# Recurrent-loop scheduling rework: placement of body turns and candidate seeds, regrouped vector-engine waits and padding memsets, and an extra idle matmul per step

A Trainium2 kernel in raw Bass, reviewed for correctness before it was run.

## The reference

~~~python
import numpy as np
import jax
import jax.numpy as jnp
def _softmax(x, axis=-1):
    return jax.nn.softmax(x, axis=axis)
def _gelu(x):
    return jax.nn.gelu(x, approximate=True)
def _silu(x):
    return jax.nn.silu(x)
def _sigmoid(x):
    return jax.nn.sigmoid(x)
def _layernorm(x, axis=-1, eps=1e-05):
    m = jnp.mean(x, axis=axis, keepdims=True)
    v = jnp.var(x, axis=axis, keepdims=True)
    return (x - m) / jnp.sqrt(v + eps)
def _scatter_add(tgt, idx, src, axis=0):
    return tgt.at[idx].add(src)
def _segment_sum(src, seg, n):
    return jax.ops.segment_sum(src, seg, n)
kernel_name = 'mk_cond_resid_d2_seqx_r4_eb20ec'
def setup_inputs(seed: int=0):
    np.random.seed(seed)
    _w = jnp.asarray
    def _rec_inputs():
        import jax
        import jax.numpy as jnp
        _rk = jax.random.key(seed)
        x = -0.0001538 + 1 * jax.random.normal(jax.random.fold_in(_rk, 1), (2, 1024, 256), jnp.float32)
        _lenS = 1024 - jax.random.randint(jax.random.fold_in(_rk, 7), (2,), 0, max(1, 1024 // 4) + 1, jnp.int32)
        _lenS2 = 1024 - jax.random.randint(jax.random.fold_in(_rk, 8), (2,), 0, max(1, 1024 // 4) + 1, jnp.int32)
        cond_1024 = 0.00782532 + 1.00527 * jax.random.normal(jax.random.fold_in(_rk, 11), (2, 256), jnp.float32)
        return (x, cond_1024)
    x, cond_1024 = _rec_inputs()
    def _L0_cond_setup():
        import jax, jax.numpy as jnp
        import numpy as np
        NUM_EXPERTS = 4
        TOP_K = 2
        key = jax.random.key(seed)
        ks = jax.random.split(key, 16)
        B, L, D, E, H = (8, 192, 256, NUM_EXPERTS, 1024)
        s = 0.02
        return {'context_c': jax.random.normal(ks[0], (B, L, D), jnp.float32), 'time_cond': jax.random.normal(ks[1], (B, D), jnp.float32), 'gate_w': jax.random.normal(ks[2], (3 * D, E), jnp.float32) * s, 'gate_b': jnp.zeros((E,), jnp.float32), 'time_w': jax.random.normal(ks[3], (D, 2 * E), jnp.float32) * s, 'time_b': jnp.zeros((2 * E,), jnp.float32), 'ew1': jax.random.normal(ks[4], (E, D, H), jnp.float32) * s, 'eb1': jnp.zeros((E, H), jnp.float32), 'ew2': jax.random.normal(ks[5], (E, H, D), jnp.float32) * s, 'eb2': jnp.zeros((E, D), jnp.float32), 'sw1': jax.random.normal(ks[6], (D, H), jnp.float32) * s, 'sb1': jnp.zeros((H,), jnp.float32), 'sw2': jax.random.normal(ks[7], (H, D), jnp.float32) * s, 'sb2': jnp.zeros((D,), jnp.float32)}
    _L0_cond_all = _L0_cond_setup()
    _L0_cond_in = {k: v for k, v in _L0_cond_all.items() if k in ('gate_w', 'gate_b', 'time_w', 'time_b', 'ew1', 'eb1', 'ew2', 'eb2', 'sw1', 'sb1', 'sw2', 'sb2')}
    del _L0_cond_all
    def _L1_cond_setup():
        import jax, jax.numpy as jnp
        import numpy as np
        B, T, D_IN, V_IN, E = (64, 128, 256, 256, 256)
        key = jax.random.key(seed)
        ks = jax.random.split(key, 16)
        s = 0.01
        return {'video': jax.random.normal(ks[0], (B, V_IN), jnp.float32), 'seq': jax.random.normal(ks[1], (B, T, D_IN), jnp.float32), 'W_z': jax.random.normal(ks[2], (D_IN, E), jnp.float32) * s, 'U_z': jax.random.normal(ks[3], (E, E), jnp.float32) * s, 'C_z': jax.random.normal(ks[4], (V_IN, E), jnp.float32) * s, 'b_z': jnp.zeros((E,), jnp.float32), 'W_r': jax.random.normal(ks[5], (D_IN, E), jnp.float32) * s, 'U_r': jax.random.normal(ks[6], (E, E), jnp.float32) * s, 'C_r': jax.random.normal(ks[7], (V_IN, E), jnp.float32) * s, 'b_r': jnp.zeros((E,), jnp.float32), 'W': jax.random.normal(ks[8], (D_IN, E), jnp.float32) * s, 'U': jax.random.normal(ks[9], (E, E), jnp.float32) * s, 'C': jax.random.normal(ks[10], (V_IN, E), jnp.float32) * s, 'b': jnp.zeros((E,), jnp.float32)}
    _L1_cond_all = _L1_cond_setup()
    _L1_cond_in = {k: v for k, v in _L1_cond_all.items() if k in ('W_z', 'U_z', 'C_z', 'b_z', 'W_r', 'U_r', 'C_r', 'b_r', 'W', 'U', 'C', 'b')}
    del _L1_cond_all
    return {'x': x, 'cond_1024': cond_1024, 'L0_cond_gate_w': _L0_cond_in['gate_w'], 'L0_cond_gate_b': _L0_cond_in['gate_b'], 'L0_cond_time_w': _L0_cond_in['time_w'], 'L0_cond_time_b': _L0_cond_in['time_b'], 'L0_cond_ew1': _L0_cond_in['ew1'], 'L0_cond_eb1': _L0_cond_in['eb1'], 'L0_cond_ew2': _L0_cond_in['ew2'], 'L0_cond_eb2': _L0_cond_in['eb2'], 'L0_cond_sw1': _L0_cond_in['sw1'], 'L0_cond_sb1': _L0_cond_in['sb1'], 'L0_cond_sw2': _L0_cond_in['sw2'], 'L0_cond_sb2': _L0_cond_in['sb2'], 'L1_cond_W_z': _L1_cond_in['W_z'], 'L1_cond_U_z': _L1_cond_in['U_z'], 'L1_cond_C_z': _L1_cond_in['C_z'], 'L1_cond_b_z': _L1_cond_in['b_z'], 'L1_cond_W_r': _L1_cond_in['W_r'], 'L1_cond_U_r': _L1_cond_in['U_r'], 'L1_cond_C_r': _L1_cond_in['C_r'], 'L1_cond_b_r': _L1_cond_in['b_r'], 'L1_cond_W': _L1_cond_in['W'], 'L1_cond_U': _L1_cond_in['U'], 'L1_cond_C': _L1_cond_in['C'], 'L1_cond_b': _L1_cond_in['b']}
def reference(x, cond_1024, L0_cond_gate_w, L0_cond_gate_b, L0_cond_time_w, L0_cond_time_b, L0_cond_ew1, L0_cond_eb1, L0_cond_ew2, L0_cond_eb2, L0_cond_sw1, L0_cond_sb1, L0_cond_sw2, L0_cond_sb2, L1_cond_W_z, L1_cond_U_z, L1_cond_C_z, L1_cond_b_z, L1_cond_W_r, L1_cond_U_r, L1_cond_C_r, L1_cond_b_r, L1_cond_W, L1_cond_U, L1_cond_C, L1_cond_b):
    import jax
    import jax.numpy as jnp
    def _L0_cond_ref(context_c, time_cond, gate_w, gate_b, time_w, time_b, ew1, eb1, ew2, eb2, sw1, sb1, sw2, sb2):
        import jax, jax.numpy as jnp
        import numpy as np
        NUM_EXPERTS = 4
        TOP_K = 2
        B, L, D = context_c.shape
        E, K = (NUM_EXPERTS, TOP_K)
        L_head = L_wrist = L // 3
        head = context_c[:, :L_head]
        wrist = context_c[:, L_head:L_head + L_wrist]
        proprio = context_c[:, L_head + L_wrist:]
        full_agg = context_c.mean(axis=1)
        hp_agg = jnp.concatenate([head, proprio], axis=1).mean(axis=1)
        wp_agg = jnp.concatenate([wrist, proprio], axis=1).mean(axis=1)
        gate_in = jnp.concatenate([full_agg, hp_agg, wp_agg], axis=-1)
        gate_logits = gate_in @ gate_w + gate_b
        mod = jax.nn.silu(time_cond) @ time_w + time_b
        scale, shift = jnp.split(mod, 2, axis=-1)
        gate_logits = gate_logits * (1.0 + scale) + shift
        gate_scores = jax.nn.softmax(gate_logits, axis=-1)
        topk_w, topk_i = jax.lax.top_k(gate_scores, K)
        topk_w = topk_w / (topk_w.sum(axis=-1, keepdims=True) + 1e-08)
        onehot = (topk_i[..., None] == jnp.arange(E)[None, None, :]).astype(context_c.dtype)
        w_be = jnp.sum(topk_w[..., None] * onehot, axis=1)
        mask = np.ones((E, L), dtype=np.float32)
        mask[1, L_head:L_head + L_wrist] = 0.0
        mask[2, :L_head] = 0.0
        mask = jnp.asarray(mask)
        out = jnp.zeros_like(context_c)
        for e in range(E):
            h = jax.nn.gelu(context_c @ ew1[e] + eb1[e], approximate=True)
            y = h @ ew2[e] + eb2[e]
            out = out + w_be[:, e][:, None, None] * mask[e][None, :, None] * y
        shared = jax.nn.gelu(context_c @ sw1 + sb1, approximate=True) @ sw2 + sb2
        return out + shared
    def _L1_cond_ref(video, seq, W_z, U_z, C_z, b_z, W_r, U_r, C_r, b_r, W, U, C, b):
        import jax, jax.numpy as jnp
        import numpy as np
        B, T, D_IN, V_IN, E = (64, 128, 256, 256, 256)
        vz = video @ C_z + b_z
        vr = video @ C_r + b_r
        vh = video @ C + b
        xz = jnp.einsum('btd,de->bte', seq, W_z)
        xr = jnp.einsum('btd,de->bte', seq, W_r)
        xh = jnp.einsum('btd,de->bte', seq, W)
        def step(h, xs):
            xzt, xrt, xht = xs
            z = jax.nn.sigmoid(xzt + h @ U_z + vz)
            r = jax.nn.sigmoid(xrt + h @ U_r + vr)
            hh = jnp.tanh(xht + r * h @ U + vh)
            h_new = (1.0 - z) * h + z * hh
            return (h_new, h_new)
        h0 = jnp.zeros((seq.shape[0], U.shape[0]), seq.dtype)
        xs = (jnp.swapaxes(xz, 0, 1), jnp.swapaxes(xr, 0, 1), jnp.swapaxes(xh, 0, 1))
        _, out_t = jax.lax.scan(step, h0, xs)
        return jnp.swapaxes(out_t, 0, 1)
    x = x + _L0_cond_ref(x, cond_1024, L0_cond_gate_w, L0_cond_gate_b, L0_cond_time_w, L0_cond_time_b, L0_cond_ew1, L0_cond_eb1, L0_cond_ew2, L0_cond_eb2, L0_cond_sw1, L0_cond_sb1, L0_cond_sw2, L0_cond_sb2)
    x = x + _L1_cond_ref(cond_1024, x, L1_cond_W_z, L1_cond_U_z, L1_cond_C_z, L1_cond_b_z, L1_cond_W_r, L1_cond_U_r, L1_cond_C_r, L1_cond_b_r, L1_cond_W, L1_cond_U, L1_cond_C, L1_cond_b)
    return x
_drawn_inputs = setup_inputs
def setup_inputs(seed=0):
    import zlib
    import numpy as np
    out = dict(_drawn_inputs(seed))
    spreads = {'L0_cond_gate_b': (0.0, 2.0),
     'L0_cond_time_b': (0.0, 0.8),
     'L0_cond_eb1': (0.0, 0.371),
     'L0_cond_eb2': (0.0, 0.1),
     'L0_cond_sb1': (0.0, 0.1),
     'L0_cond_sb2': (0.0, 0.1),
     'L1_cond_b_z': (0.0, 2.0),
     'L1_cond_b_r': (0.0, 2.0),
     'L1_cond_b': (0.0, 0.1)}
    factors = {'L0_cond_gate_w': 64.0,
     'L1_cond_W_z': 7.171,
     'L1_cond_U_z': 43.974,
     'L1_cond_C_z': 8.0,
     'L1_cond_W_r': 23.462,
     'L1_cond_U_r': 64.0,
     'L1_cond_C_r': 27.024,
     'L1_cond_U': 4.077,
     'L0_cond_time_w': 5.751}
    for name, (base, spread) in spreads.items():
        noise = np.random.default_rng([zlib.crc32(name.encode()), seed]).standard_normal(out[name].shape)
        drawn = base * np.exp(spread * noise) if base else spread * noise
        out[name] = jnp.asarray(drawn.astype(out[name].dtype))
    for name, factor in factors.items():
        out[name] = (out[name] * factor).astype(out[name].dtype)
    return out
~~~

## The kernel before

This version passed the check below.

Parts that the change does not touch are left out, as marked.

~~~python
from contextlib import ExitStack
import numpy as np
import concourse.bass as bass
from concourse import mybir
ALU = mybir.AluOpType
ACT = mybir.ActivationFunctionType
AX = mybir.AxisListType
F32 = mybir.dt.float32
F16 = mybir.dt.float16
BF16 = mybir.dt.bfloat16
I32 = mybir.dt.int32
P = 128
GATES = 3
R, Z, C = range(GATES)
GAIN = 2.0 ** 12
FP16_MAX = 65504.0
TOKENS = 64
STEPS = 16
TILES_HELD = 12
FIRST_LAG = 10
LAG = 3
RANK = 512
FILL = 40
H_FILL = 20
IDLE_FILL = (256, 384)
IDLE_AT = 128
def moe_gru_kernel(nc, x, cond, gate_w, gate_b, time_w, time_b, ew1, eb1, ew2, eb2, sw1, sb1, sw2, sb2,
                   w_z, u_z, c_z, b_z, w_r, u_r, c_r, b_r, w_h, u_h, c_h, b_h, branch_mask, out):
    B, T, D = x.shape
    E, _, H = ew1.shape
    BR = E + 1
    KC = D // P
    CT = TOKENS
    CH = T // CT
    COLS = CT * B
    REGION = KC * COLS
    HT = H // P
    SC = STEPS * B
    ST = KC * B
    BODIES = CT // STEPS
    XT = T // P
    THIRD = T // 3
    assert KC == 2 and B == 2 and D == 2 * P and 2 * REGION == RANK and E == 4
    w_in = [w_r, w_z, w_h]
    u_in = [u_r, u_z, u_h]
    c_in = [c_r, c_z, c_h]
    b_in = [b_r, b_z, b_h]
    MASKED = {1: (THIRD, 2 * THIRD), 2: (0, THIRD)}
    def token_ranges(c, e):
        lo, hi = MASKED.get(e, (0, 0))
        cuts = sorted({0, CT, *(min(max(v - c * CT, 0), CT) for v in (lo, hi))})
        return [(a, b, not lo <= c * CT + a < hi) for a, b in zip(cuts, cuts[1:])]
    FIRST_BRANCHES = [e for e in (0, 1, 3, 4, 2) if any(on for *_, on in token_ranges(0, e))]
    TILES = [[(e, j) for e in (FIRST_BRANCHES if c == 0 else range(BR)) for j in range(HT)] for c in range(CH)]
    TILE0 = [sum(map(len, TILES[:c])) for c in range(CH + 1)]
    SCALED = {}
    for c in range(CH):
        n_scaled = 0 if c < 2 else SCALED[TILE0[c] - 1]
        for i, (e, j) in enumerate(TILES[c]):
            n_scaled += e < E
            SCALED[TILE0[c] + i] = n_scaled
    UP, DOWN, BIAS, TURN, PROJECT, IDLE = "up", "down", "bias", "turn", "project", "idle"
    SIDE = {(t, w): [] for t in range(CT) for w in range(2)}
    TURNS = [(t, 1) for t in range(1, CT, STEPS)]
    for slot in TURNS:
        SIDE[slot].append((TURN, 0, 0))
    units = []
    for i in range(BR * HT + LAG):
        if i < BR * HT:
            units += [(UP, i, 0), *([(IDLE, i, 0)] if i < LAG else []), (UP, i, 1)]
        if i == LAG:
            units += [(BIAS, 0, 0), (BIAS, 0, 1)]
        if i >= LAG:
            units += [(DOWN, i - LAG, 0), (DOWN, i - LAG, 1)]
    for t in range(CT):
        for w in range(2):
            while units and len(SIDE[t, w]) < 1 + w:
                SIDE[t, w].append(units.pop(0))
                DOWN_STEP = t
    assert not units
    GELU_STEP = {}
    for (t, w), some in SIDE.items():
        for kind, i, k in some:
            if kind == UP and k == 1:
                GELU_STEP.setdefault(t + w, []).append(i)
    RESIDUAL_STEP = DOWN_STEP + 1
    projections = {w: [(g, m, k) for g in ((C,), (R, Z))[w] for m in range(KC) for k in range(KC)] for w in range(2)}
    for t in range(RESIDUAL_STEP + 1, CT):
        for w in range(2):
            while projections[w] and len(SIDE[t, w]) < 1 + w:
                SIDE[t, w].append((PROJECT, *projections[w].pop(0)))
    assert not any(projections.values())
    SEEDS = {(24, 0): (C, 0), (26, 0): (C, 1), (24, 1): (R, 0), (26, 1): (R, 1), (28, 1): (Z, 0), (30, 1): (Z, 1)}
    ROW_B1, ROW_BG, ROW_COND = 0, BR * HT, BR * HT + GATES * KC
    ROWS = ROW_COND + B * KC
    ctx = ExitStack()
    with ctx:
        def sb(name, shape, dt=F32):
            return ctx.enter_context(nc.sbuf_tensor(name, shape, dt))
        def pb(name):
            return ctx.enter_context(nc.psum_tensor(name, [P, RANK], F32))
        def sem(name):
            return ctx.enter_context(nc.semaphore(name))
        x_rows = sb("x_rows", [P, XT, B, D])
        feat = sb("feat", [P, KC, T * B])
        expert_w = sb("expert_w", [P, BR, B])
        nothing = sb("nothing", [P, B])
        branch_rows = sb("branch_rows", [P, T * B])
        branch_w = sb("branch_w", [BR, B])
        mask_rows = sb("mask_rows", [BR, T])
        bias2_rows = sb("bias2_rows", [P, D])
        up_w = sb("up_w", [P, BR, KC, H])
        down_w = sb("down_w", [P, BR, HT, D])
        hidden = sb("hidden", [P, TILES_HELD, COLS])
        small_rows = sb("small_rows", [P, P])
        small_cols = sb("small_cols", [P, ROWS])
        wx = sb("wx", [P, GATES, KC, D])
        uf = sb("uf", [P, GATES, KC, D])
        cf = sb("cf", [P, GATES, KC, D])
        u_high = sb("u_high", [P, GATES, KC, D], F16)
        u_mid = sb("u_mid", [P, GATES, KC, D], F16)
        gate_bias = sb("gate_bias", [P, GATES, KC, B])
        out_feat = sb("out_feat", [P, 2, KC, SC])
        out_rows = sb("out_rows", [SC, 2, D])
        ident = sb("ident", [P, P])
        ident16 = sb("ident16", [P, P], BF16)
        ones = sb("ones", [P, P])
        gate_w_sb = sb("gate_w_sb", [P, 3, KC, E])
        time_w_sb = sb("time_w_sb", [P, KC, 2 * E])
        bias_row = sb("bias_row", [1, 3 * E])
        umax = sb("umax", [P, 1])
        table_probe = sb("table_probe", [P, 1])
        uall = sb("uall", [P, 1])
        w_scale = sb("w_scale", [P, 1])
        h_unscale = sb("h_unscale", [P, 1])
        half_s = sb("half_s", [P, ST])
        seg_part = sb("seg_part", [P, KC * B, 8])
        agg = sb("agg", [P, 3, KC, B])
        cond_tanh = sb("cond_tanh", [P, B * KC])
        cond_silu = sb("cond_silu", [P, B * KC])
        modul = sb("modul", [B, 2 * E])
        logit = sb("logit", [B, E])
        small = sb("small", [B, 8])
        score = sb("score", [B, E])
        above = sb("above", [B, E, E])
        equal = sb("equal", [B, E, E])
        before = sb("before", [B, E, E])
        rank = sb("rank", [B, E])
        picked = sb("picked", [B, BR])
        spread = sb("spread", [B, BR, B])
        keep_warm = sb("keep_warm", [P, RANK], BF16)
        h_cur = sb("h_cur", [P, H_FILL // B, 2 * ST])
        h_two = sb("h_two", [P, 1 + H_FILL // B, ST], F16)
        z_sum = sb("z_sum", [P, ST])
        h_high16, h_low = h_two[:, 0, :], h_two[:, 1:, :]
        p_cur = sb("p_cur", [P, KC, FILL])
        p_low = sb("p_low", [P, KC, FILL], F16)
        blend = sb("blend", [P, 2 * ST])
        half_h = sb("half_h", [P, ST])
        h_bits = h_cur[:, :, :].bitcast(BF16)
        p_bits = p_cur[:, :, :].bitcast(BF16)
        h_now = h_cur[:, 0, 1:2 * ST:2]
        h_high = h_bits[:, 0, 3:4 * ST:4]
        gate_ps = [pb("r_ps"), pb("z_ps"), pb("c_ps")]
        rc_tanh_ps = pb("rc_tanh_ps")
        z_tanh_ps = pb("z_tanh_ps")
        up_ps = [pb("up0_ps"), pb("up1_ps")]
        y_ps = pb("y_ps")
        turn_ps = [rc_tanh_ps, z_tanh_ps]
        tanh_r, tanh_z = rc_tanh_ps[:, 0:ST], z_tanh_ps[:, 0:ST]
# ... lines 171 to 173 left out
        rows_ps = z_tanh_ps[0:SC, 128:128 + D]
        gain = lambda g: 2.0 * GAIN if g == C else GAIN
        gate_v = [g[:, :].rearrange("p (r m t b) -> p r m t b", r=2, m=KC, b=B) for g in gate_ps]
        x_in = [sem(f"x_in{i}") for i in range(XT // 2)]
# ... lines 178 to 183 left out
        down_in = [sem(f"down_in{e}") for e in range(BR)]
        warm_made = sem("warm_made")
        ident_made = sem("ident_made")
        pool_chain = sem("pool_chain")
# ... lines 188 to 219 left out
        preact = sem("preact")
        z_summed = sem("z_summed")
        act_done = sem("act_done")
        part_ready = sem("part_ready")
        blended = sem("blended")
        body_added = sem("body_added")
        turned = sem("turned")
        turned_copied = sem("turned_copied")
        out_written = [sem(f"out_written{i}") for i in range(2)]
        PARTS_STEP = 6
        P_HIGH, P_LOW, Z_CLEAR, H_HIGH, H_LOW, H_HIGH16 = 1, 2, 3, 4, 5, 6
        BLEND_STEP = 3
        block = ctx.enter_context(nc.Block())
        def scale_tile(engine, c, n, e, done):
            some = token_ranges(c, e)
            for a, b, on in some:
                cols = hidden[:, n % TILES_HELD, a * B:b * B].rearrange("p (t b) -> p t b", b=B)
# ... lines 237 to 240 left out
        def _(sp):
            for i in range(XT // 2):
                for b in range(B):
                    sp.dma_start(x_rows[:, 2 * i:2 * i + 2, b, :],
                                 x[b, 2 * i * P:(2 * i + 2) * P, :].rearrange("(c p) d -> p c d", p=P)
                                 ).then_inc(x_in[i], 16)
            def load_mats(to, some, done):
                for g in range(GATES):
                    sp.dma_start(to[:, g, :, :], some[g].rearrange("(k p) n -> p k n", p=P)).then_inc(done, 16)
            def load_up(e):
                w1 = ew1[e, :, :] if e < E else sw1
# ... lines 252 to 275 left out
            for i in range(2):
                sp.wait_ge(out_written[i], CH * BODIES // 2 * B * 16)
        @block.gpsimd
        def _(pool):
# ... lines 280 to 284 left out
            pool.wait_ge(ident_made, 2)
            pool.tensor_copy(ident16[:, :], ident[:, :]).then_inc(ident_made, 1)
            pool.memset(bias2_rows[:, :], 0.0).then_inc(rows_cleared, 1)
            pool.memset(branch_rows[:, :], 0.0).then_inc(rows_cleared, 1)
            pool.wait_ge(umax_local, 1)
            pool.partition_all_reduce(uall[:, :], umax[:, :], P,
                                      bass.bass_isa.ReduceOp.max).then_inc(umax_shared, 1)
            pool.wait_ge(expert_w_made, 1)
            for c in range(1, CH):
# ... lines 294 to 299 left out
        def _(act):
# ... lines 301 to 337 left out
            def gate_tanh(s, g):
                c, t = divmod(s, CT)
                if g == Z:
                    act.wait_ge(z_summed, s + 1)
                    before_tanh = z_sum[:, :].rearrange("p (m b) -> p m b", b=B)
                else:
# ... lines 344 to 362 left out
            for s in range(T):
# ... lines 364 to 370 left out
                if t % STEPS == 2 and s >= STEPS:
                    act.wait_ge(blended, (s + 1) * BLEND_STEP + 2)
                    copy_rows(s // STEPS - 1)
            copy_rows(CH * BODIES - 1)
        @block.vector
        def _(dve):
            chain = [0]
            def link(ins):
                chain[0] += 1
                ins.then_inc(setup_chain, 1)
                dve.wait_ge(setup_chain, chain[0])
            dve.memset(keep_warm[:, :], 1.0).then_inc(warm_made, 1)
            dve.memset(before[:, :, :], 0.0)
            dve.memset(nothing[:, :], 0.0)
            dve.memset(p_cur[:, :, :], 0.0)
            dve.memset(p_low[:, :, :], 0.0)
            dve.memset(h_two[:, :, :], 0.0)
            dve.memset(h_cur[:, :, :], 0.0).then_inc(part_ready, PARTS_STEP)
            dve.memset(blend[:, :], 0.0)
            link(dve.memset(picked[:, :], 1.0))
            dve.memset(half_h[:, :], 0.0).then_inc(blended, BLEND_STEP)
            for e in range(1, E):
                last = dve.memset(before[:, e, 0:e], 1.0)
            link(last)
            for q, (lo, hi) in enumerate(((0, 2 * P), (2 * P, THIRD), (THIRD, 4 * P), (4 * P, 2 * THIRD),
                                          (2 * THIRD, 6 * P), (6 * P, 7 * P), (7 * P, T))):
                if q == 2:
                    dve.wait_ge(rows_turned, 1)
                    dve.tensor_copy(small_cols[:, :], y_ps[:, 0:ROWS]).then_inc(cols_copied, 1)
                if q == 3:
                    dve.wait_ge(silu_tanh, 1)
# ... lines 402 to 446 left out
            dve.wait_ge(weights_shared, 1)
            dve.tensor_copy(branch_w[:, :], y_ps[0:BR, 16:16 + B])
            dve.tensor_copy(expert_w[:, :, :].rearrange("p e b -> p (e b)"), y_ps[:, 0:BR * B]
                            ).then_inc(expert_w_made, 1)
            dve.wait_ge(expert_w_made, 1)
            dve.wait_ge(gate_in, 16 * 7)
            def make_rows(lo, hi):
                return dve.tensor_tensor(
                    branch_rows[0:BR, lo * B:hi * B].rearrange("e (t b) -> e t b", b=B),
                    mask_rows[:, lo:hi].unsqueeze(2).broadcast_to([BR, hi - lo, B]),
                    branch_w[:, :].unsqueeze(1).broadcast_to([BR, hi - lo, B]), ALU.mult)
            dve.wait_ge(rows_cleared, 2)
            make_rows(0, CT).then_inc(rows_made, 1)
            def scale_first(lo, hi):
                for i in range(lo, hi):
# ... lines 462 to 467 left out
            link(dve.tensor_reduce(umax[:, :], uf[:, :, :, :].rearrange("p g k n -> p (g k n)"), AX.X,
                                   ALU.max, apply_absolute_value=True))
            dve.tensor_scalar(umax[:, :], umax[:, :], 2.0 ** -100, None, ALU.max).then_inc(umax_local, 1)
            dve.wait_ge(gbias_summed, 1)
            gb = gate_ps[0][:, 0:GATES * KC * B].rearrange("p (g k b) -> p (g k) b", k=KC, b=B)
# ... lines 473 to 482 left out
            link(dve.tensor_scalar(w_scale[:, :], w_scale[:, :], 2.0 ** 14, GAIN * 2.0 ** -6, ALU.mult, ALU.min))
            link(dve.tensor_scalar(w_scale[:, :], w_scale[:, :], GAIN * 2.0 ** -14, None, ALU.max))
            link(dve.reciprocal(half_s[:, 0:1], w_scale[:, :]))
            link(dve.tensor_scalar(half_s[:, 0:1], half_s[:, 0:1], 0.5 * GAIN, None, ALU.mult))
            dve.tensor_copy(half_s[:, 1:ST], half_s[:, 0:1].broadcast_to([P, ST - 1]))
            dve.tensor_scalar(h_unscale[:, :], w_scale[:, :], 1.0 / GAIN, None, ALU.mult)
            def seed(c, g, m):
                dve.tensor_copy(gate_v[g][:, c % 2, m, :, :],
                                gate_bias[:, g, m, :].unsqueeze(1).broadcast_to([P, CT, B])).then_inc(seeded, 1)
            def mats(w, g):
                return w[:, g, :, :].rearrange("p k n -> p (k n)")
            for g in range(GATES):
                dve.tensor_scalar(mats(uf, g), mats(uf, g), w_scale[:, :], FP16_MAX, ALU.mult, ALU.min
                                  ).then_inc(u_chain, 1)
                scale_first(10 + 4 * g, 11 + 4 * g)
                dve.wait_ge(u_chain, 2 * g + 1)
                dve.tensor_scalar(mats(u_high, g), mats(uf, g), -FP16_MAX, None, ALU.max).then_inc(u_chain, 1)
                scale_first(11 + 4 * g, 12 + 4 * g)
                dve.wait_ge(u_chain, 2 * g + 2)
                dve.scalar_tensor_tensor(mats(u_mid, g), mats(uf, g), -FP16_MAX, mats(u_high, g), ALU.max,
                                         ALU.subtract).then_inc(u_split, 1)
                scale_first(12 + 4 * g, 14 + 4 * g)
            dve.wait_ge(gbias_made, 1)
            dve.wait_ge(banks_marked, 1)
            for g in range(GATES):
                for m in range(KC):
                    seed(0, g, m)
                    scale_first(22 + g * KC + m, 23 + g * KC + m)
            dve.memset(cand, 0.0)
            scale_first(28, len(TILES[0]))
            make_rows(CT, T).then_inc(rows_made, 1)
            def residual(c, k):
                if k == 0:
                    dve.wait_ge(down_done, TILE0[c + 1])
                here = feat[:, k, c * COLS:(c + 1) * COLS]
                dve.tensor_tensor(here, y_ps[:, k * COLS:(k + 1) * COLS], here, ALU.add).then_inc(feat_ready, 1)
            for k in range(KC):
                residual(0, k)
            def side(c, t, window):
                if c == CH - 1:
                    return
                if (t, window) in SEEDS:
                    seed(c + 1, *SEEDS[t, window])
                if t == RESIDUAL_STEP:
                    residual(c + 1, window)
            sq = lambda ap: ap.rearrange("p (m b) -> p m b", b=B)
            for s in range(T):
                c, t = divmod(s, CT)
                parts = s * PARTS_STEP
                dve.wait_ge(act_done, s * GATES + R + 1)
                dve.wait_ge(part_ready, parts + H_HIGH)
                dve.scalar_tensor_tensor(p_cur[:, :, 0:B], sq(tanh_r), 1.0, sq(h_now), ALU.add, ALU.mult
                                         ).then_inc(part_ready, 1)
                dve.wait_ge(preact, s * GATES + Z + 1)
                here = gate_v[Z][:, c % 2, :, :, :]
                if t == 0:
                    dve.tensor_copy(sq(z_sum[:, :]), here[:, :, 0, :]).then_inc(z_summed, 1)
                else:
                    dve.tensor_reduce(sq(z_sum[:, :]), here[:, :, t - 1:t + 1, :].rearrange("p m t b -> p m b t"),
                                      AX.X, ALU.add).then_inc(z_summed, 1)
                dve.wait_ge(part_ready, parts + PARTS_STEP + P_HIGH)
                dve.tensor_tensor(p_low[:, :, 0:B], p_cur[:, :, 0:B], p_bits[:, :, 1:2 * B:2], ALU.subtract
                                  ).then_inc(part_ready, 1)
                dve.wait_ge(z_summed, s + 1)
                dve.memset(here[:, :, t, :], 0.0).then_inc(part_ready, 1)
                dve.wait_ge(act_done, s * GATES + Z + 1)
                dve.wait_ge(blended, (s + 1) * BLEND_STEP)
                dve.scalar_tensor_tensor(blend_v[:, :, 0], tanh_z, 1.0, half_s[:, :], ALU.add, ALU.mult
                                         ).then_inc(blended, 1)
                dve.scalar_tensor_tensor(blend_v[:, :, 1], tanh_z, 1.0, half_h[:, :], ALU.subtract, ALU.mult
                                         ).then_inc(blended, 1)
                side(c, t, 1)
                dve.wait_ge(act_done, s * GATES + C + 1)
                dve.wait_ge(blended, (s + 1) * BLEND_STEP + 2)
                dve.tensor_tensor_scan(h_cur[:, 0, :], cand, blend[:, :], 0.0, ALU.mult, ALU.add
                                       ).then_inc(part_ready, 1)
                dve.wait_ge(part_ready, parts + PARTS_STEP + H_HIGH)
                dve.tensor_tensor(h_low[:, 0, :], h_now, h_high, ALU.subtract).then_inc(part_ready, 1)
                dve.tensor_copy(h_high16, h_high).then_inc(part_ready, 1)
                dve.tensor_scalar(half_h[:, :], h_now, -0.5, None, ALU.mult).then_inc(blended, 1)
                body, row = divmod(s, STEPS)
                if row == 0 and body >= 2:
                    dve.wait_ge(turned, body - 1)
                last = dve.scalar_tensor_tensor(
                    out_feat[:, body % 2, :, row * B:(row + 1) * B], sq(h_now), h_unscale[:, :],
                    feat[:, :, s * B:(s + 1) * B], ALU.mult, ALU.add)
                if row == STEPS - 1:
                    last.then_inc(body_added, 1)
                if t < CT - 1:
                    side(c, t + 1, 0)
        @block.tensor
        def _(pe):
            mm = pe.matmul
            def idle(columns, bank=0, start=False):
                mm(up_ps[bank][:, IDLE_AT:IDLE_AT + columns], ident16[:, :], keep_warm[:, 0:columns],
                   start=start, stop=True, skip_group_check=True)
            pe.wait_ge(ident_made, 3)
            pe.wait_ge(warm_made, 1)
            for i in range(XT):
                if i % 2 == 0:
                    pe.wait_ge(x_in[i // 2], B * 16)
                if i >= 2:
                    pe.wait_ge(x_copied, i - 1)
                for k in range(KC):
                    for b in range(B):
                        at = (k * B + b) * P
                        last = pe.transpose(turn_ps[i % 2][:, at:at + P], x_rows[:, i, b, k * P:(k + 1) * P],
                                            ident[:, :])
                last.then_inc(x_turned, 1)
                for _ in range(2):
                    idle(IDLE_FILL[1], start=True)
                if i == 1:
                    pe.wait_ge(small_in, 16 * (2 + GATES + 1))
                    pe.transpose(y_ps[:, 0:ROWS], small_rows[0:ROWS, :], ident[0:ROWS, 0:ROWS]).then_inc(rows_turned, 1)
            pe.wait_ge(gate_in, 16 * 7)
            pe.wait_ge(silu_made, 1)
            silu_v = cond_silu[:, :].rearrange("p (b k) -> p k b", k=KC)
            for k in range(KC):
                mm(y_ps[0:B, 64:64 + 2 * E], silu_v[:, k, :], time_w_sb[:, k, :], start=(k == 0), stop=False,
                   skip_group_check=True)
            mm(y_ps[0:B, 64:64 + 2 * E], ones[0:1, 0:B], bias_row[:, 0:2 * E], start=False, stop=True,
               skip_group_check=True)
            cond_v = small_cols[:, ROW_COND:ROW_COND + B * KC].rearrange("p (b k) -> p k b", k=KC)
            def cond_part(g):
                for m in range(KC):
                    at = (g * KC + m) * B
                    for k in range(KC):
                        last = mm(gate_ps[0][:, at:at + B], cf[:, g, k, m * P:(m + 1) * P], cond_v[:, k, :],
                                  start=(g == 0 and m == 0 and k == 0), stop=(k == KC - 1),
                                  skip_group_check=True)
                return last
            def up(c, i, k):
                e, j = TILES[c][i]
                n = TILE0[c] + i
                if k == 0:
                    if c <= 1 and j == 0:
                        pe.wait_ge(up_in[e], 16)
                    if n >= 2:
                        pe.wait_ge(gelu_done, n - 1)
                last = mm(up_ps[n % 2][:, 0:COLS], up_w[:, e, k, j * P:(j + 1) * P],
                          feat[:, k, c * COLS:(c + 1) * COLS], start=(k == 0), stop=(k == KC - 1),
                          skip_group_check=True)
                if k == KC - 1:
                    last.then_inc(up_done, 1)
            def down(c, i, m):
                e, j = TILES[c][i]
                n = TILE0[c] + i
                if m == 0:
                    if c <= 1 and j == 0:
                        pe.wait_ge(down_in[e], 16)
                    if e == E:
                        pe.wait_ge(gelu_done, n + 1)
                    elif c == 0:
                        pe.wait_ge(scaled_first, SCALED[n])
                    else:
                        pe.wait_ge(scaled, SCALED[n])
                last = mm(y_ps[:, m * COLS:(m + 1) * COLS], down_w[:, e, j, m * P:(m + 1) * P],
                          hidden[:, n % TILES_HELD, :], start=False, stop=(m == KC - 1), skip_group_check=True)
                if m == KC - 1:
                    last.then_inc(down_done, 1)
            def output_bias(c, m):
                if m == 0:
                    if c > 0:
                        pe.wait_ge(feat_ready, c * KC)
                    if c <= 1:
                        pe.wait_ge(rows_made, c + 1)
                mm(y_ps[:, m * COLS:(m + 1) * COLS], bias2_rows[:, m * P:(m + 1) * P],
                   branch_rows[:, c * COLS:(c + 1) * COLS], start=(m == 0), stop=False, skip_group_check=True)
            def project(c, g, m, k):
                at = (c % 2) * REGION + m * COLS
                mm(gate_ps[g][:, at:at + COLS], wx[:, g, k, m * P:(m + 1) * P], feat[:, k, c * COLS:(c + 1) * COLS],
                   start=False, stop=False, skip_group_check=True)
            def turn_body(n):
                pe.wait_ge(body_added, n + 1)
                for k in range(KC):
                    last = pe.transpose(rows_ps[:, k * P:(k + 1) * P], out_feat[:, n % 2, k, :], ident[:, :])
                last.then_inc(turned, 1)
            first_tiles = len(TILES[0])
            for i in range(first_tiles + FIRST_LAG):
                if i < first_tiles:
                    for k in range(KC):
                        up(0, i, k)
                if i == 4:
                    pe.wait_ge(agg_made, 1)
                    for q in range(3):
                        for k in range(KC):
                            mm(y_ps[0:B, 64 + 2 * E:64 + 3 * E], agg[:, q, k, :], gate_w_sb[:, q, k, :], start=False,
                               stop=False, skip_group_check=True)
                    mm(y_ps[0:B, 64 + 2 * E:64 + 3 * E], ones[0:1, 0:B], bias_row[:, 2 * E:3 * E], start=False,
                       stop=True, skip_group_check=True).then_inc(logits_made, 1)
                if i == 8:
                    pe.wait_ge(cond_mats_in, 16 * GATES)
# ... lines 675 to 677 left out
                if i == FIRST_LAG:
# ... lines 679 to 681 left out
                    mm(y_ps[0:BR, 16:16 + B], picked[:, :], ident[0:B, 0:B], start=False, stop=True,
                       skip_group_check=True).then_inc(weights_shared, 1)
                if i == FIRST_LAG + 1:
                    for m in range(KC):
# ... lines 686 to 689 left out
                if i == FIRST_LAG + 8:
                    pe.wait_ge(gbias_made, 1)
                    pe.wait_ge(warm_made, 1)
                    for g in range(GATES):
                        last = mm(gate_ps[g][:, :], keep_warm[:, 0:P], keep_warm[:, :], start=True, stop=True,
# ... lines 695 to 706 left out
            HIGH_PRODUCTS = [(m, k, w) for m in range(KC) for k in range(KC) for w in (u_high, u_mid)]
            MID_PRODUCTS = [(m, k, u_mid) for m in range(KC) for k in range(KC)]
            LOW_PRODUCTS = [(m, k, u_high) for m in range(KC) for k in range(KC)]
# ... lines 710 to 712 left out
            def multiply_loaded(to, weights, moving, stop):
                return pe.add_instruction(mybir.InstMatmult(
                    name=nc.get_next_instruction_name(), engine=mybir.EngineType.PE,
                    ins=[pe.lower_ap(moving), pe.lower_ap(weights, for_matmul_weights=True)],
                    outs=[pe.lower_ap(to)], start_tensor_calc=False, stop_tensor_calc=stop, ldweights=False,
                    tile_size=(P, P), tile_position=(0, 0), bass_skip_group_check=True))
            def recur(s, g, low, product, last_of_sum=False, loaded=False):
                m, k, w = product
                c, t = divmod(s, CT)
                at = (c % 2) * REGION + m * COLS + t * B
                width = B if last_of_sum else min(FILL if g == C else H_FILL, RANK - at)
                if g == C:
                    moving = p_low[:, k, 0:width] if low else p_bits[:, k, 1:2 * width:2]
                elif low:
                    moving = h_low[:, 0:width // B, k * B:(k + 1) * B]
                else:
                    moving = h_bits[:, 0:width // B, 4 * k * B + 3:4 * (k + 1) * B:4]
                if loaded:
                    return multiply_loaded(gate_ps[g][:, at:at + width], w[:, g, k, m * P:(m + 1) * P], moving,
                                           last_of_sum)
                return mm(gate_ps[g][:, at:at + width], w[:, g, k, m * P:(m + 1) * P], moving, start=False,
                          stop=last_of_sum, skip_group_check=True)
            def recur_two(s, product, last_of_sum):
                m, k, w = product
                c, t = divmod(s, CT)
                at = (c % 2) * REGION + m * COLS + (t - 1) * B
                width = 2 * B if last_of_sum else min(H_FILL, RANK - at)
                return mm(gate_ps[Z][:, at:at + width], w[:, Z, k, m * P:(m + 1) * P],
                          h_two[:, 0:width // B, k * B:(k + 1) * B], start=False, stop=last_of_sum,
                          skip_group_check=True)
            def side(c, t, window):
                for what, *of in SIDE[t, window]:
                    if what == TURN:
                        n = c * BODIES + t // STEPS
                        if n > 0:
                            pe.wait_ge(blended, (c * CT + t + 1) * BLEND_STEP + 2)
                            if n > 1:
                                pe.wait_ge(turned_copied, n - 1)
                            turn_body(n - 1)
                    elif what == IDLE:
                        if c < CH - 1:
                            idle(IDLE_FILL[window], (TILE0[c + 1] + of[0]) % 2)
                    elif c < CH - 1:
                        i, k = of[0], of[1]
                        if what == UP:
# ... lines 758 to 760 left out
                        elif what == BIAS:
                            output_bias(c + 1, k)
                        else:
                            g, m, k = of
                            if m == 0 and k == 0:
                                pe.wait_ge(feat_ready, (c + 2) * KC)
                                pe.wait_ge(seeded, (c + 2) * GATES * KC)
                            if g == Z and k == 0:
                                pe.wait_ge(part_ready, (c * CT + t + 1) * PARTS_STEP + Z_CLEAR)
                            project(c + 1, g, m, k)
                real = 0 if c == CH - 1 else sum(what != TURN for what, *_ in SIDE[t, window])
                turning = (t, window) in TURNS
                if real == 0 or c == CH - 1:
                    for _ in range(1 + window - turning):
                        idle(IDLE_FILL[window])
            for s in range(T):
                c, t = divmod(s, CT)
                parts = s * PARTS_STEP
                load(R, HIGH_PRODUCTS[0])
                pe.wait_ge(part_ready, parts + H_HIGH)
                recur(s, R, False, HIGH_PRODUCTS[0], loaded=True)
                for product in HIGH_PRODUCTS[1:]:
                    recur(s, R, False, product)
                load(R, LOW_PRODUCTS[0])
                pe.wait_ge(part_ready, parts + H_LOW)
                recur(s, R, True, LOW_PRODUCTS[0], loaded=True)
                for product in LOW_PRODUCTS[1:]:
                    last = recur(s, R, True, product, product is LOW_PRODUCTS[-1])
                last.then_inc(preact, 1)
                for product in MID_PRODUCTS:
                    recur(s, Z, False, product)
                if t == 0:
                    for product in LOW_PRODUCTS:
                        recur(s, Z, False, product)
                    for product in LOW_PRODUCTS:
                        last = recur(s, Z, True, product, product is LOW_PRODUCTS[-1])
                else:
                    pe.wait_ge(part_ready, parts + H_HIGH16)
                    for product in LOW_PRODUCTS:
                        last = recur_two(s, product, product is LOW_PRODUCTS[-1])
                last.then_inc(preact, 1)
                side(c, t, 0)
                load(C, HIGH_PRODUCTS[0])
                pe.wait_ge(part_ready, parts + PARTS_STEP + P_HIGH)
                recur(s, C, False, HIGH_PRODUCTS[0], loaded=True)
                for product in HIGH_PRODUCTS[1:]:
                    recur(s, C, False, product)
                load(C, LOW_PRODUCTS[0])
                pe.wait_ge(part_ready, parts + PARTS_STEP + P_LOW)
                recur(s, C, True, LOW_PRODUCTS[0], loaded=True)
                for product in LOW_PRODUCTS[1:]:
                    last = recur(s, C, True, product, product is LOW_PRODUCTS[-1])
                last.then_inc(preact, 1)
                side(c, t, 1)
            turn_body(CH * BODIES - 1)
_INS = ['x', 'cond_1024', 'L0_cond_gate_w', 'L0_cond_gate_b', 'L0_cond_time_w', 'L0_cond_time_b',
        'L0_cond_ew1', 'L0_cond_eb1', 'L0_cond_ew2', 'L0_cond_eb2', 'L0_cond_sw1', 'L0_cond_sb1',
        'L0_cond_sw2', 'L0_cond_sb2', 'L1_cond_W_z', 'L1_cond_U_z', 'L1_cond_C_z', 'L1_cond_b_z',
        'L1_cond_W_r', 'L1_cond_U_r', 'L1_cond_C_r', 'L1_cond_b_r', 'L1_cond_W', 'L1_cond_U',
        'L1_cond_C', 'L1_cond_b']
def kernel(**inputs):
    import concourse.bacc as bacc
    from concourse.bass_utils import run_bass_kernel_spmd
    nc = bacc.Bacc("TRN2", target_bir_lowering=False, num_devices=1)
    arrays = {f"in_{name}": np.ascontiguousarray(inputs[name]) for name in _INS}
    b, t, d = arrays["in_x"].shape
    branches = arrays["in_L0_cond_ew1"].shape[0] + 1
    mask = np.ones((branches, t), np.float32)
    mask[1, t // 3:2 * (t // 3)] = 0.0
    mask[2, :t // 3] = 0.0
    arrays["in_branch_mask"] = mask
    args = [nc.dram_tensor(name, a.shape, mybir.dt.from_np(a.dtype), kind="ExternalInput").ap()
            for name, a in arrays.items()]
    out = nc.dram_tensor("out", (b, t, d), F32, kind="ExternalOutput").ap()
    moe_gru_kernel(nc, *args, out)
    r = run_bass_kernel_spmd(nc, [arrays], core_ids=[0])
    return r.results[0]["out"]
~~~

## The change

The change evens out the timing of the 1024 recurrent steps without altering the arithmetic. Body transposes go after the other side work in their window, and the candidate-gate seeds move to steps that hold no gelu. The vector engine gets a constant instruction count per step through small memsets to a spare tile, and waits that are already met move to the head of the step. A short matmul into unused columns of the `y_ps` bank keeps the PE array busy before the candidate product.

~~~diff
--- before.py
+++ after.py
@@ -22,9 +22,11 @@
 RANK = 512
 FILL = 40
 H_FILL = 20
 IDLE_FILL = (256, 384)
+IDLE_SHORT = 96
 IDLE_AT = 128
+LEAD_PADS = 8
 def moe_gru_kernel(nc, x, cond, gate_w, gate_b, time_w, time_b, ew1, eb1, ew2, eb2, sw1, sb1, sw2, sb2,
                    w_z, u_z, c_z, b_z, w_r, u_r, c_r, b_r, w_h, u_h, c_h, b_h, branch_mask, out):
     B, T, D = x.shape
     E, _, H = ew1.shape
@@ -61,10 +63,9 @@
             SCALED[TILE0[c] + i] = n_scaled
     UP, DOWN, BIAS, TURN, PROJECT, IDLE = "up", "down", "bias", "turn", "project", "idle"
     SIDE = {(t, w): [] for t in range(CT) for w in range(2)}
     TURNS = [(t, 1) for t in range(1, CT, STEPS)]
-    for slot in TURNS:
-        SIDE[slot].append((TURN, 0, 0))
+    places = lambda t, w: 1 + w - ((t, w) in TURNS)
     units = []
     for i in range(BR * HT + LAG):
         if i < BR * HT:
             units += [(UP, i, 0), *([(IDLE, i, 0)] if i < LAG else []), (UP, i, 1)]
@@ -73,9 +74,9 @@
         if i >= LAG:
             units += [(DOWN, i - LAG, 0), (DOWN, i - LAG, 1)]
     for t in range(CT):
         for w in range(2):
-            while units and len(SIDE[t, w]) < 1 + w:
+            while units and len(SIDE[t, w]) < places(t, w):
                 SIDE[t, w].append(units.pop(0))
                 DOWN_STEP = t
     assert not units
     GELU_STEP = {}
@@ -86,12 +87,15 @@
     RESIDUAL_STEP = DOWN_STEP + 1
     projections = {w: [(g, m, k) for g in ((C,), (R, Z))[w] for m in range(KC) for k in range(KC)] for w in range(2)}
     for t in range(RESIDUAL_STEP + 1, CT):
         for w in range(2):
-            while projections[w] and len(SIDE[t, w]) < 1 + w:
+            while projections[w] and len(SIDE[t, w]) < places(t, w):
                 SIDE[t, w].append((PROJECT, *projections[w].pop(0)))
     assert not any(projections.values())
-    SEEDS = {(24, 0): (C, 0), (26, 0): (C, 1), (24, 1): (R, 0), (26, 1): (R, 1), (28, 1): (Z, 0), (30, 1): (Z, 1)}
+    for slot in TURNS:
+        SIDE[slot].append((TURN, 0, 0))
+    c_seeds = [t for t in range(22, CT, 2) if t - 1 not in GELU_STEP][:KC]
+    SEEDS = {**{(t, 0): (C, m) for m, t in enumerate(c_seeds)}, (24, 1): (R, 0), (26, 1): (R, 1), (28, 1): (Z, 0), (30, 1): (Z, 1)}
     ROW_B1, ROW_BG, ROW_COND = 0, BR * HT, BR * HT + GATES * KC
     ROWS = ROW_COND + B * KC
     ctx = ExitStack()
     with ctx:
@@ -130,8 +134,9 @@
         bias_row = sb("bias_row", [1, 3 * E])
         umax = sb("umax", [P, 1])
         table_probe = sb("table_probe", [P, 1])
         uall = sb("uall", [P, 1])
+        spare = sb("spare", [P, 1 + LEAD_PADS])
         w_scale = sb("w_scale", [P, 1])
         h_unscale = sb("h_unscale", [P, 1])
         half_s = sb("half_s", [P, ST])
         seg_part = sb("seg_part", [P, KC * B, 8])
@@ -524,14 +529,26 @@
                 if (t, window) in SEEDS:
                     seed(c + 1, *SEEDS[t, window])
                 if t == RESIDUAL_STEP:
                     residual(c + 1, window)
+            def extras(s):
+                c, t = divmod(s, CT)
+                between = ((t, 0), (t - 1, 1))
+                some = sum(slot in SEEDS or slot[0] == RESIDUAL_STEP for slot in between)
+                assert some <= 1
+                return some if c < CH - 1 else 0
+            for i in range(LEAD_PADS):
+                dve.memset(spare[:, 1 + i:2 + i], 0.0)
             sq = lambda ap: ap.rearrange("p (m b) -> p m b", b=B)
             for s in range(T):
                 c, t = divmod(s, CT)
                 parts = s * PARTS_STEP
+                if extras(s) == 0:
+                    dve.memset(spare[:, 0:1], 0.0)
                 dve.wait_ge(act_done, s * GATES + R + 1)
-                dve.wait_ge(part_ready, parts + H_HIGH)
+                dve.wait_ge(part_ready, parts + H_HIGH16 if s else parts + H_HIGH)
+                dve.wait_ge(blended, (s + 1) * BLEND_STEP)
+                dve.wait_ge(z_summed if s else warm_made, max(s, 1))
                 dve.scalar_tensor_tensor(p_cur[:, :, 0:B], sq(tanh_r), 1.0, sq(h_now), ALU.add, ALU.mult
                                          ).then_inc(part_ready, 1)
                 dve.wait_ge(preact, s * GATES + Z + 1)
                 here = gate_v[Z][:, c % 2, :, :, :]
@@ -543,11 +560,11 @@
                 dve.wait_ge(part_ready, parts + PARTS_STEP + P_HIGH)
                 dve.tensor_tensor(p_low[:, :, 0:B], p_cur[:, :, 0:B], p_bits[:, :, 1:2 * B:2], ALU.subtract
                                   ).then_inc(part_ready, 1)
                 dve.wait_ge(z_summed, s + 1)
+                dve.wait_ge(part_ready, parts + PARTS_STEP + P_LOW)
                 dve.memset(here[:, :, t, :], 0.0).then_inc(part_ready, 1)
                 dve.wait_ge(act_done, s * GATES + Z + 1)
-                dve.wait_ge(blended, (s + 1) * BLEND_STEP)
                 dve.scalar_tensor_tensor(blend_v[:, :, 0], tanh_z, 1.0, half_s[:, :], ALU.add, ALU.mult
                                          ).then_inc(blended, 1)
                 dve.scalar_tensor_tensor(blend_v[:, :, 1], tanh_z, 1.0, half_h[:, :], ALU.subtract, ALU.mult
                                          ).then_inc(blended, 1)
@@ -575,8 +592,11 @@
             mm = pe.matmul
             def idle(columns, bank=0, start=False):
                 mm(up_ps[bank][:, IDLE_AT:IDLE_AT + columns], ident16[:, :], keep_warm[:, 0:columns],
                    start=start, stop=True, skip_group_check=True)
+            def idle_beside_y(columns):
+                mm(y_ps[:, KC * COLS:KC * COLS + columns], ident16[:, :], keep_warm[:, 0:columns],
+                   start=False, stop=True, skip_group_check=True)
             pe.wait_ge(ident_made, 3)
             pe.wait_ge(warm_made, 1)
             for i in range(XT):
                 if i % 2 == 0:
@@ -799,8 +819,10 @@
                     for product in LOW_PRODUCTS:
                         last = recur_two(s, product, product is LOW_PRODUCTS[-1])
                 last.then_inc(preact, 1)
                 side(c, t, 0)
+                if t != RESIDUAL_STEP:
+                    idle_beside_y(IDLE_SHORT)
                 load(C, HIGH_PRODUCTS[0])
                 pe.wait_ge(part_ready, parts + PARTS_STEP + P_HIGH)
                 recur(s, C, False, HIGH_PRODUCTS[0], loaded=True)
                 for product in HIGH_PRODUCTS[1:]:
~~~

## The check

The check is the build for the chip, then a run in the instruction-level simulator with its race detector on. The run must end, and the outputs must be finite and agree with the reference within bounds. The ways it can end:

A. it passes
B. a data race: two accesses to the same memory (SBUF, PSUM or DRAM) that nothing orders, a PSUM bank conflict among them
C. a semaphore race: a wait that different increments can meet, or an increment or clear that is not ordered with a wait and can change what the wait sees
D. deadlock or hang: instructions wait on each other for ever, whether the build finds the cycle, the simulator stops, or the run times out
E. NaN or inf turns up in an output or on the way
F. wrong values: finite, but they differ from the reference by more than the check allows
G. a read of memory that was never written or still holds another tile's data, or an access out of bounds
H. the build refuses the kernel: no space, an operand or instruction that the hardware rules do not allow, or a check of the builder such as low-precision accumulation
I. the chip stops the program with an error

## The review, before the run

**`y_ps`, the only bank with a new writer.** `idle_beside_y` writes columns 256–351. `residual` reads columns 0–255 of the same bank on the vector engine, so disjoint columns do not help; the accesses must be ordered.

The 165 side units fill 164 places through step 55, so `DOWN_STEP` = 56 and `RESIDUAL_STEP` = 57.
- `residual(c+1, 0)` is issued at the end of vector step 56, after the wait on `act_done` for C of step 56. That follows PE's C products, which follow the step-56 idle matmul.
- `residual(c+1, 1)` runs inside vector step 57. PE skips its idle there through `if t != RESIDUAL_STEP`.
- At step 58, `side(c, 58, 0)` holds the first C projection. Its `pe.wait_ge(feat_ready, (c + 2) * KC)` comes before the idle matmul, so both residual reads are done.
- At step 0, the chunk-0 projections need feat from `residual(0, k)`. PE has therefore passed those reads, and the earlier setup reads of `y_ps`. That wait is in an omitted part, but the previous version needed it too.
- The last chunk has no residual.

**Written-bits of `y_ps`.** The idle matmul uses `start=False`, so it clears nothing that the DOWN sums need. `output_bias` with `m == 0` clears the whole bank's bits, as the Trainium skill's PSUM page describes, so the first idle write overwrites rather than adding to unwritten data. Later ones add 1.0 at most a few dozen times. Nobody reads those columns. The existing `idle` into bank 1 of `up_ps` follows the same pattern.

**Loaded weights.** The new matmul stands before `load(C, HIGH_PRODUCTS[0])`, and the turn ends before the next `load(R, ...)`. No preloaded stationary operand is replaced.

**Seeds.** From steps 18 to 32, gelu steps fall on t ≡ 0, 1, 2 mod 4, so `c_seeds` = [24, 28]. Six seeds per chunk remain, matching `(c + 2) * GATES * KC`, and all precede step 58. A window-0 C seed runs after ACT has read C of step t−1. It also precedes `p_cur` of step t, whose P_HIGH gates PE's next C products. The C bank is free.

**Turns.** Each turn window still takes one unit, so unit slots do not move. The unit now before the turn is IDLE at step 1, UP at 17, DOWN at 33 and DOWN at 49. The UP at 17 waits for the gelu of tile 11, which ACT does at step 15, before `copy_rows` at step 18. No cycle appears. The transpose into `z_tanh_ps` still waits for both blends of step t and precedes PE's Z products of step t+1.

**Vector waits.** At the start of step s, `part_ready` is 6s+6, `blended` is 3(s+1) and `z_summed` is s. The new waits ask for 6s+6 (4 at s=0), 3(s+1) and s (`warm_made` ≥ 1 at s=0). All are met by earlier vector instructions. The added P_LOW wait asks for 6s+8, exactly the value after `p_low`. The moved `blended` wait still precedes every read of `half_h`.

**`spare`.** The eight lead pads use distinct columns 1–8. Column 0 is rewritten in each step where `extras(s)` is 0, but the H_HIGH wait in each step orders successive writes through in-order completion, which `out_feat` already relies on. Nothing reads it. It adds 36 bytes to about 165 KB per partition.

**`extras` assertion.** Steps 24, 25, 27, 28, 29, 31, 57 and 58 each count one, and no step counts two. The assertion holds.

**Numerics.** No operand, dtype or accumulation order of a result changes.

**Least trust:** the bank sharing of `idle_beside_y` with `residual` around steps 56–58. It closes at each edge.

Chances: A 90%, B 4%, C 1%, D 1%, E 1%, F 1%, G 0.5%, H 1%, I 0.5%.

Forecast: A

## The result

The version passed the check. It also gave the right result on a Trainium2 chip.

## Which parts matter

Each of these was run through the same check:

- the change without its part at lines 532 to 549 (from `dve.wait_ge(act_done, s * GATES + R + 1)`) of the kernel before: passed the check
- the change without its part at lines 579 to 803 (from `pe.wait_ge(ident_made, 3)`) of the kernel before: passed the check

## Why

The version passes because each new access meets an ordering that was already in the code or is skipped where there is none. The changed semaphore waits ask only for values that earlier instructions have already produced.

**The new writer of `y_ps`.** `idle_beside_y` writes columns 256 to 351 of the bank whose columns 0 to 255 `residual` reads. Different columns of one bank do not remove a conflict, so the two must be ordered.

- There are 165 side units and 56·3 − 4 = 164 places through step 55. `DOWN_STEP` is therefore 56 and `RESIDUAL_STEP` is 57.
- `residual(c+1, 0)` ends vector step 56, behind the wait on `act_done` for gate C. PE issues the step-56 idle matmul before those C products, so the write is finished.
- `residual(c+1, 1)` runs inside vector step 57. PE's only waits between the two reads and its step-57 idle place concern the recurrence, so nothing there orders the pair. `if t != RESIDUAL_STEP:` removes the write.
- At step 58, `side(c, t, 0)` runs first. Its first projection holds `pe.wait_ge(feat_ready, (c + 2) * KC)`, which both reads must satisfy before PE reaches the next idle matmul.

Without the guard, the step-57 write and the reads of the bank would be unordered, which is a bank conflict. With the idle call ahead of `side(c, t, 0)`, step 58 would still be ordered by the `H_HIGH` wait at its head, which the scan of step 57 meets behind both reads on the vector engine. Neither variant was run.

**Written-bits.** The idle matmul passes `start=False`. A start there would clear the bits of the whole bank, as the Trainium skill's PSUM page describes, and the open DOWN sums would be overwritten. That would give wrong values (not run). `output_bias` with `m == 0` clears the bits first, so the first idle write overwrites unwritten bytes instead of adding to them.

**Stationary operand.** The call stands before `load(C, HIGH_PRODUCTS[0])`. Between that load and the `loaded=True` product, which sets `ldweights=False`, it would leave `ident16` in the array (not run).

**Vector waits.** At the head of step s, `part_ready` is 6s + 6, `blended` is 3(s + 1) and `z_summed` is s. The new waits ask for at most these. The added wait for `P_LOW` asks for 6s + 8, the value just after `p_low` is written. Asking for `Z_CLEAR` there would make the engine wait for the memset behind the wait (not run).

**Turns and seeds.** A turn still shares its window with one unit, so unit slots do not move. `c_seeds` comes to 24 and 28. A C seed listed for step t runs after ACT's C of step t − 1 and ahead of step t's `p_cur`, which gates PE's next C products. Six seeds per chunk still match `(c + 2) * GATES * KC`.

**What the runs decide.** The version without the part at lines 532 to 549, which takes in the wait changes and the `spare[:, 0:1]` memset inserted before line 532, passed, and so did the version without the idle matmul. Neither part is needed to pass the check, and neither hides a fault that the check reports. No run left out only the turn order, the seed steps or the `spare` memsets. No run removed the guard, so its necessity rests on reading. The order at step 0 depends partly on lines left out above.

## On a chip

This version also gave the right result on a Trainium2 chip. The Trainium skill's PSUM page says two engines in one bank and quadrant at once raise an error and can return wrong data, so order around steps 56 to 58 must come from waits and not from timing; one good run does not measure a margin. Whether the extra matmul keeps the PE clock up is a question of speed that nothing shown settles.

## The review in hindsight

The forecast was right. The deciding step was to treat disjoint columns of `y_ps` as no protection, and then to close steps 56, 57 and 58 one by one with `act_done`, the skip and `feat_ready`. The counts for `part_ready`, `blended` and `c_seeds` also hold.

One count is wrong, without effect. "Later ones add 1.0 at most a few dozen times" is too low. The clear comes at step 4 of a chunk, so one cycle holds 63 idle writes. The last clear is in the chunk before the last, and 59 + 63 = 122 writes follow it. The values stay small and finite, and no printed line reads those columns.

The review also ties the skipped idle matmul to the second residual read alone. The first read can still be running when PE reaches step 57: PE's latest vector wait there is for `H_HIGH16`, which is signalled before that read is issued. The skip protects both.

## What to carry to other kernels

When a filler matmul is put into unused columns of a live PSUM bank, check three things: which other engines read or write any column of that bank and what orders each access, that it does not start a sum and clear the bank's written-bits, and that it does not stand between a weight load and a product that relies on it. When waits move to the head of a loop trip, write down each semaphore's value there and compare it with the number asked for. A change made for speed can still be unsafe in the accesses it adds and in the orders it moves, so check both.
